# A change to a kernel

A Trainium2 kernel in raw Bass for eight cores. Each change is traced through the code before it is run; then its result is given, and at the end why.

## The inputs

From the reference program:

~~~python
kernel_name = 'mk_prb_d1_jaxref_1024_b3e958'
def setup_inputs(seed: int = 0):
    np.random.seed(seed)
    _w = jnp.asarray
    def _L0_attn_setup():
        import jax, jax.numpy as jnp
        import numpy as np
        EMBED_DIM = 1024
        NUM_HEADS = 16
        HEAD_DIM = EMBED_DIM // NUM_HEADS
        key = jax.random.key(seed)
        k1, k2, k3 = jax.random.split(key, 3)
        B, S, E = (2, 2048, EMBED_DIM)
        x = jax.random.normal(k1, (B, S, E), dtype=jnp.float32)
        w_qkv = jax.random.normal(k2, (3 * E, E), dtype=jnp.float32) * (1.0 / np.sqrt(E))
        w_out = jax.random.normal(k3, (E, E), dtype=jnp.float32) * (1.0 / np.sqrt(E))
        return {'x': x, 'w_qkv': w_qkv, 'w_out': w_out}
    _L0_attn_in = _L0_attn_setup()
    def _L0_ffn_setup():
        import jax, jax.numpy as jnp
        import numpy as np
        B, S, D, H, E, K = (4, 2048, 1024, 4096, 4, 2)
        key = jax.random.key(seed)
        ks = jax.random.split(key, 7)
        s1 = 1.0 / np.sqrt(D)
        s2 = 1.0 / np.sqrt(H)
        return {'x': jax.random.normal(ks[0], (B, S, D), jnp.float32), 'w1': jax.random.uniform(ks[1], (E, D, H), jnp.float32, -s1, s1), 'b1': jax.random.uniform(ks[2], (E, H), jnp.float32, -s1, s1), 'w2': jax.random.uniform(ks[3], (E, H, D), jnp.float32, -s2, s2), 'b2': jax.random.uniform(ks[4], (E, D), jnp.float32, -s2, s2), 'wr': jax.random.uniform(ks[5], (D, E), jnp.float32, -s1, s1), 'br': jax.random.uniform(ks[6], (E,), jnp.float32, -s1, s1)}
    _L0_ffn_in = _L0_ffn_setup()
    _d = {
        "L0_attn_x": _L0_attn_in["x"],
        "L0_attn_w_qkv": _L0_attn_in["w_qkv"],
        "L0_attn_w_out": _L0_attn_in["w_out"],
        "L0_ffn_w1": _L0_ffn_in["w1"],
        "L0_ffn_b1": _L0_ffn_in["b1"],
        "L0_ffn_w2": _L0_ffn_in["w2"],
        "L0_ffn_b2": _L0_ffn_in["b2"],
        "L0_ffn_wr": _L0_ffn_in["wr"],
        "L0_ffn_br": _L0_ffn_in["br"],
    }
    _x0 = _d["L0_attn_x"]
    _d["L0_attn_x"] = jax.random.normal(jax.random.fold_in(jax.random.key(seed), 1), (8, 2048, 1024), dtype=_x0.dtype)
    del _x0
    return _d
~~~

## The kernel

This version passes the check below. Parts that the changes do not touch are left out, as marked.

~~~python
import contextlib
import numpy as np
import concourse.bass as bass
import concourse.mybir as mybir
from concourse.bass_utils import run_bass_kernel_spmd
F32 = mybir.dt.float32
BF16 = mybir.dt.bfloat16
I32 = mybir.dt.int32
AF = mybir.ActivationFunctionType
ALU = mybir.AluOpType
AX = mybir.AxisListType
S = 2048
D = 1024
NE = 4
HID = 4096
NTS = 16
NDC = 8
NPAIR = 8
PITCH = 1152
FULL = 1024
CAP = 1088
ENGINES = ("sync", "gpsimd", "tensor", "vector", "scalar")
class _Plan:
    def __init__(self):
        self.blocks = [{e: [] for e in ENGINES}]
        self.conds = {}
    def brk(self, cond=None):
        self.blocks.append({e: [] for e in ENGINES})
        if cond is not None:
            self.conds[len(self.blocks) - 1] = cond
    def emit(self, eng, fn):
        self.blocks[-1][eng].append(fn)
    def choose(self, cond, arms):
        def two(e, eng, a, b):
            with e.If(cond(eng)):
                for f in a:
                    f(e)
            with e.Else():
                for f in b:
                    f(e)
        for eng in ENGINES:
            a, b = arms[0][eng], arms[1][eng]
            self.emit(eng, lambda e, eng=eng, a=a, b=b: two(e, eng, a, b))
    def run(self, nc):
        for k, blk_ops in enumerate(self.blocks):
            if not any(blk_ops[e] for e in ENGINES):
                continue
            cond = self.conds.get(k)
            def body(e, ops):
                if cond is None:
                    for f in ops:
                        f(e)
                else:
                    with e.If(cond(e)):
                        for f in ops:
                            f(e)
            with nc.Block() as blk:
                for eng, add in (("sync", blk.sync), ("gpsimd", blk.gpsimd), ("tensor", blk.tensor),
                                 ("vector", blk.vector), ("scalar", blk.scalar)):
                    ops = blk_ops[eng]
                    if ops:
                        add(lambda e, ops=ops: body(e, ops))
def build_nc():
    nc = bass.Bass("TRN2", target_bir_lowering=False)
    x_h = nc.dram_tensor("x", [S, D], F32, kind="ExternalInput")
    wqk_h = nc.dram_tensor("wqk", [NPAIR, 128, 2048], F32, kind="ExternalInput")
    wv_h = nc.dram_tensor("wv", [2, 128, 4096], F32, kind="ExternalInput")
    wo_h = nc.dram_tensor("wo", [128, 8192], F32, kind="ExternalInput")
    w1_h = nc.dram_tensor("w1", [NE, D, HID], F32, kind="ExternalInput")
    b1_h = nc.dram_tensor("b1", [NE, HID], F32, kind="ExternalInput")
    w2_h = nc.dram_tensor("w2", [NE, HID, D], F32, kind="ExternalInput")
    b2_h = nc.dram_tensor("b2", [NE, D], F32, kind="ExternalInput")
    wr_h = nc.dram_tensor("wrt", [NE, D], F32, kind="ExternalInput")
    br_h = nc.dram_tensor("br", [NE], F32, kind="ExternalInput")
    y_h = nc.dram_tensor("y", [S, D], F32, kind="ExternalOutput")
    xn_h = nc.dram_tensor("xn_tm", [S, D], BF16, kind="Internal")
    base = (nc.sbuf_base + 31) // 32 * 32
    def at(name, shape, dt, off):
        return nc.alloc_sbuf_tensor_at(name, shape, dt, offset=base + off)
    top = [0]
    def small(name, shape, dt=F32):
        size = 2 if dt == BF16 else 4
        for s in shape[1:]:
            size *= s
        t = at(name, shape, dt, top[0])
        top[0] += (size + 31) // 32 * 32
        return t
# ... lines 88 to 130 left out
    nmxi = small("nmxi", [128, 1], I32)
    nei = small("nei", [128, 4], I32)
# ... lines 133 to 144 left out
    gate_sb = small("gate_sb", [128, 64])
    SMALL = 14080
# ... lines 147 to 176 left out
    gacc = at("gacc", [128, 1024], F32, o_v + 36864)
    c8 = at("c8", [8, 1024], F32, o_p + 16384)
    cst = at("cst", [128, 1024], BF16, o_wp + 6144)
    dst4 = [at(f"dst{i}", [128, 1024], F32, o_cat + 36864 + 4096 * i) for i in range(4)]
    gw = at("gw", [128, 4096], BF16, o_v + 40960)
# ... lines 182 to 187 left out
    def xtile(ts):
        return xt[ts - ts % 2][:, (ts % 2) * 1024:(ts % 2 + 1) * 1024]
    P01 = nc.alloc_psum_tensor("P01", [128, 1024], F32)
    P23 = nc.alloc_psum_tensor("P23", [128, 1024], F32)
    P45 = nc.alloc_psum_tensor("P45", [128, 1024], F32)
    P67 = nc.alloc_psum_tensor("P67", [128, 1024], F32)
    SB = [P01, P23]
    FB = [P67[:, 0:512], P67[:, 512:1024]]
# ... lines 196 to 200 left out
    sem = {n: ctx.enter_context(nc.semaphore(n)) for n in names}
    C = {n: 0 for n in sem}
    P = _Plan()
    def W(eng, s, v):
        if v > 0:
            P.emit(eng, lambda e, s=s, v=v: e.wait_ge(sem[s], v))
    def I(eng, s, fn, n=1):
        if n >= 16 and C[s] > 0:
            W(eng, s, C[s])
        C[s] += n
        v = C[s]
        P.emit(eng, lambda e, fn=fn, s=s, n=n: fn(e).then_inc(sem[s], n))
        return v
    def E(eng, fn):
        P.emit(eng, fn)
    def VD(fn):
        E("vector", fn)
        E("vector", lambda v: v.drain())
# ... lines 219 to 230 left out
    def load_wqk(hp):
        v_wq[hp] = I("gpsimd", f"SWQ{hp % 2}", lambda g: g.dma_start(wp[hp % 2][:], wqk_h.ap()[hp]), 16)
    def load_wv(i):
        I("gpsimd", f"SWV{i}", lambda g: g.dma_start(wv[i][:], wv_h.ap()[i]), 16)
# ... lines 235 to 259 left out
        for e_ in range(NE):
# ... lines 261 to 275 left out
    def bias_columns():
        W("tensor", "SX", v_b1)
        v_t = 0
        for e_ in range(NE):
            v_t = I("tensor", "ST", lambda t, e_=e_: t.transpose(
                P45[0:128, e_ * 32:(e_ + 1) * 32], b1st[0:32, e_ * 128:(e_ + 1) * 128], ident[0:32, 0:32]))
        W("scalar", "ST", v_t)
        return I("scalar", "SS", lambda s: s.activation(b1_sb[:], P45[:, 0:128], AF.Identity))
# ... lines 284 to 292 left out
    mv3 = mv[:].rearrange("p (t c) -> p t c", c=2)
    def group(key, pre, mms, evict):
        def gen():
            b = bank_i[0] % 2
# ... lines 297 to 309 left out
    def qk_group(hp, tt, isq, eng="vector"):
# ... lines 311 to 313 left out
        def pre():
            return [(f"SWQ{hp % 2}", v_wq[hp])] + [xn_ev[ts] for ts in range(tt * 4, tt * 4 + 4)]
        mms = [lambda t, bank, dc=dc: t.matmul(
            bank, w[:, dc * 256 + o:dc * 256 + o + 128],
            xn_fm[:, dc * S + tt * 512:dc * S + (tt + 1) * 512],
            start=(dc == 0), stop=(dc == NDC - 1)) for dc in range(NDC)]
        def evict(bank, v):
            W("vector", "ST", v)
            if hp == 1 and tt == 0:
                W("vector", *u_read[0])
            e = I("vector", "SV", lambda d: d.tensor_copy(dst[:, tt * 512:(tt + 1) * 512], bank))
            (q_ev if isq else k_ev)[(hp, tt)] = ("SV", e)
            return ("SV", e)
        return group(("q" if isq else "k", hp, tt), pre, mms, evict)
    def v_group(half, ts, on_act):
        def pre():
            return [(f"SWV{half}", 16), xn_ev[ts]]
        mms = [lambda t, bank, dc=dc: t.matmul(
            bank, xn_fm[:, dc * S + ts * 128:dc * S + (ts + 1) * 128],
            wv[half][:, dc * 512:(dc + 1) * 512],
            start=(dc == 0), stop=(dc == NDC - 1)) for dc in range(NDC)]
        def evict(bank, v):
            dst = bass.AP(v_sb, (ts * NPAIR + half * 4) * 192,
                          [[NTS * NPAIR * 192, 128], [192, 4], [128, 2], [1, 64]])
            src = bank.rearrange("p (g h c) -> p g h c", g=4, h=2)
            if on_act:
                W("scalar", "ST", v)
                r = ("SS", I("scalar", "SS", lambda s: s.activation(dst, src, AF.Identity)))
            else:
                W("vector", "ST", v)
                r = ("SV", I("vector", "SV", lambda d: d.tensor_copy(dst, src)))
            v_ev[(half, ts)] = r
            return r
        return group(("v", half, ts), pre, mms, evict)
    def run_all(g):
        for _ in g:
            pass
    def logit(ts, k, half):
        if (ts, k, half) == (2, 0, 0):
            W("vector", "SWRB", v_wr)
            W("vector", "SWR", C["SWR"])
            W("vector", "SG", v_c2)
        if half == 0:
            E("vector", lambda v: v.drain())
        E("vector", lambda v: v.scalar_tensor_tensor(
            junk[:, half * 512:(half + 1) * 512], xtile(ts)[:, half * 512:(half + 1) * 512], mv[:, 2 * ts:2 * ts + 1],
            wr_bc[:, k * 1024 + half * 512:k * 1024 + (half + 1) * 512],
            ALU.subtract, ALU.mult,
            accum_out=lraw[:, half * 64 + ts * 4 + k:half * 64 + ts * 4 + k + 1]))
# ... lines 363 to 365 left out
        for ts in (2 * j, 2 * j + 1):
# ... lines 367 to 372 left out
        for ts in (2 * j, 2 * j + 1):
# ... lines 374 to 386 left out
        for ts in (2 * j, 2 * j + 1):
# ... lines 388 to 390 left out
    def norm_rows(ts, v_nm):
        W("scalar", "SS", v_nm)
        if ts >= 4:
            W("scalar", "ST", v_tr[ts - 4])
            W("scalar", f"SXN{ts % 4}", C[f"SXN{ts % 4}"])
        v_xn[ts] = I("scalar", "SS", lambda s: s.activation(
            xnb[ts % 4][:], xtile(ts), AF.Identity, bias=nmr_a[:, ts:ts + 1], scale=r_a[:, ts:ts + 1]))
        W("gpsimd", "SS", v_xn[ts])
        I("gpsimd", f"SXN{ts % 4}", lambda e: e.dma_start(
            xn_h.ap()[ts * 128:(ts + 1) * 128, :], xnb[ts % 4][:]), 16)
    def transpose_in(ts):
        tb = SB[ts % 2]
        W("tensor", "SS", v_xn[ts])
        W("tensor", *trg[ts % 2])
        for dc in range(NDC):
            fn = (lambda t, dc=dc: t.matmul(
                tb[:, dc * 128:(dc + 1) * 128], xnb[ts % 4][:, dc * 128:(dc + 1) * 128],
                identb[:], start=True, stop=True))
            if dc < NDC - 1:
                E("tensor", fn)
            else:
                v_tr[ts] = I("tensor", "ST", fn)
    def transpose_out(ts):
        eng = "vector" if ts % 2 == 0 else "scalar"
        W(eng, "ST", v_tr[ts])
        dst = bass.AP(xn_fm, ts * 128, [[NDC * S, 128], [S, NDC], [1, 128]])
        src = SB[ts % 2][:].rearrange("p (c t) -> p c t", t=128)
        if ts % 2 == 0:
            xn_ev[ts] = ("SV", I("vector", "SV", lambda v: v.tensor_copy(dst, src)))
        else:
            xn_ev[ts] = ("SS", I("scalar", "SS", lambda s: s.activation(dst, src, AF.Identity)))
        trg[ts % 2] = xn_ev[ts]
# ... lines 423 to 460 left out
    def geom(i):
        hp, qt, kb = steps[i]
        jd = max(kb - 4 * qt, 0)
        blocks = [(kb, 128 * jd, 512 - 128 * jd, 0)]
        if jd == 2:
            blocks.append((kb + 1, 384, 128, 256))
        return hp, qt, kb, blocks, blocks[-1][2] + blocks[-1][3]
    def need(key):
        while key not in done:
            fill(1)
    def emit_qk(i):
        hp, qt, kb, blocks, n = geom(i)
# ... lines 473 to 495 left out
        hp, qt, kb, blocks, n = geom(i)
# ... lines 497 to 510 left out
        hp, qt, kb, blocks, n = geom(i)
# ... lines 512 to 538 left out
                last_u[h] = ("SV", I("vector", "SV", lambda v, h=h: v.tensor_copy(
                    u[:, h * 512:(h + 1) * 512], P45[:, h * 512:(h + 1) * 512])))
# ... lines 541 to 548 left out
        eng, s = ("gpsimd", "SG") if hp < 3 else ("vector", "SV")
        def times():
            W(eng, "SS", v_rx)
            W(eng, *copied)
            for h in range(2):
                r = slice(h * 64, h * 64 + 64)
                v_mult[(hp, qt)] = (s, I(eng, s, lambda e, r=r, h=h: e.tensor_tensor(
                    cat[r, hp * S + qt * 512:hp * S + (qt + 1) * 512],
                    u[r, h * 512:(h + 1) * 512], rcp[r, :], ALU.mult)))
            u_read[0] = v_mult[(hp, qt)]
# ... lines 559 to 561 left out
    def fill(n):
        while n > 0 and fq:
            try:
                next(fq[0])
                popped[0] += 1
                n -= 1
            except StopIteration:
                fq.pop(0)
        assert n <= 0 or not fq
    dveq = []
    dveq += [lambda a=a: logit(*a) for a in first_logits]
    for ts in (0, 1, 9, 10, 11, 12, 13, 14, 15, 6, 7, 4, 5):
# ... lines 574 to 578 left out
    def values_2():
        E("vector", lambda v: v.drain())
        W("gpsimd", "SV", I("vector", "SV", lambda v: v.memset(cnt[:, 0:1], 0.0)))
        load_wv(1)
    lgt3 = lgt[:].rearrange("p (t k) -> p t k", k=4)
    rt = {}
    def r_logits():
        E("vector", lambda v: v.drain())
        VD(lambda v: v.tensor_tensor(lgt[:], lraw[:, 0:64], lraw[:, 64:128], ALU.add))
        VD(lambda v: v.tensor_tensor(lgt3, lgt3, bass.AP(r_a, 0, [[16, 128], [1, 16], [0, 4]]), ALU.mult))
        VD(lambda v: v.tensor_tensor(lgt3, lgt3, bass.AP(br_bc, 0, [[4, 128], [0, 16], [1, 4]]), ALU.add))
    def r_max():
        VD(lambda v: v.tensor_reduce(m1a[:], lgt3, AX.X, ALU.max))
        v_d = I("vector", "SV", lambda v: v.tensor_tensor(
            g2a[:].rearrange("p (t k) -> p t k", k=4), lgt3,
            bass.AP(m1a, 0, [[16, 128], [1, 16], [0, 4]]), ALU.subtract))
        W("scalar", "SV", v_d)
        rt["ex"] = I("scalar", "SS", lambda s: s.activation(exa[:], g2a[:], AF.Exp))
# ... lines 597 to 600 left out
    def r_cmp():
        E("vector", lambda v: v.tensor_tensor(cmpa4, l_j, l_e, ALU.is_gt))
        VD(lambda v: v.tensor_tensor(cmpb4, l_j, l_e, ALU.is_equal))
        VD(lambda v: v.tensor_tensor(cmpb4, cmpb4, bass.AP(lowt, 0, [[16, 128], [0, 16], [4, 4], [1, 4]]),
                                     ALU.mult))
        VD(lambda v: v.tensor_tensor(cmpa[:], cmpa[:], cmpb[:], ALU.add))
    def r_mask():
        VD(lambda v: v.tensor_reduce(cnt[:], cmpa[:].rearrange("p (q j) -> p q j", j=4), AX.X, ALU.add))
        VD(lambda v: v.tensor_single_scalar(mask2[:], cnt[:], 1.5, ALU.is_le))
    def r_gate():
        W("vector", "SS", rt["ex"])
        VD(lambda v: v.tensor_tensor(g2a[:], exa[:], mask2[:], ALU.mult))
        VD(lambda v: v.tensor_reduce(Sa[:], g2a[:].rearrange("p (t k) -> p t k", k=4), AX.X, ALU.add))
        VD(lambda v: v.reciprocal(rSa[:], Sa[:]))
    def r_gate2():
        VD(lambda v: v.tensor_tensor(
            agate[:].rearrange("p (t k) -> p t k", k=4), g2a[:].rearrange("p (t k) -> p t k", k=4),
            bass.AP(rSa, 0, [[16, 128], [1, 16], [0, 4]]), ALU.mult))
        coef3 = coef[:].rearrange("p (t k) -> p t k", k=8)
        E("vector", lambda v: v.memset(coef3[:, :, 4:8], 1.0))
        E("vector", lambda v: v.memset(coefT[:], 0.0))
        rt["coef"] = I("vector", "SV", lambda v: v.tensor_scalar(
            coef3[:, :, 0:4], agate[:].rearrange("p (t k) -> p t k", k=4), -1.0, 1.0, ALU.mult, ALU.add))
        fq.insert(1 if fq else 0, rank_group())
# ... lines 625 to 641 left out
    def r_cum():
        E("vector", lambda v: v.drain())
        E("vector", lambda v: v.tensor_copy(tid_f[:], tid_i[:]))
        VD(lambda v: v.tensor_copy(cumA[:], totf[:]))
        bufs = [cumA, cumB]
        for lev in range(4):
            d = 4 << lev
            src, dst = bufs[lev % 2], bufs[(lev + 1) % 2]
            E("vector", lambda v, src=src, dst=dst, d=d: v.tensor_copy(dst[:, 0:d], src[:, 0:d]))
            VD(lambda v, src=src, dst=dst, d=d: v.tensor_tensor(
                dst[:, d:64], src[:, d:64], src[:, 0:64 - d], ALU.add))
# ... lines 653 to 668 left out
    def r_pos():
        VD(lambda v: v.tensor_copy(posi[:], posf[:]))
        VD(lambda v: v.tensor_single_scalar(posi[:], posi[:], 7, ALU.arith_shift_right))
        VD(lambda v: v.tensor_copy(hib[:], posi[:]))
        VD(lambda v: v.scalar_tensor_tensor(lob[:], hib[:], -128.0, posf[:], ALU.mult, ALU.add))
        for tt in range(4):
            fq.insert(1 if fq else 0, coef_group(tt))
    def r_hot():
        W("vector", "SG", v_c2)
        VD(lambda v: v.tensor_tensor(
            hot[:].rearrange("p (q t) -> p q t", t=16), bass.AP(hib, 0, [[64, 128], [1, 64], [0, 16]]),
            bass.AP(iotb, 0, [[128, 128], [0, 64], [1, 16]]), ALU.is_equal))
    def r_split():
        VD(lambda v: v.tensor_copy(g1b[:], agate[:]))
        VD(lambda v: v.tensor_tensor(cumA[:], agate[:], g1b[:], ALU.subtract))
        VD(lambda v: v.tensor_copy(g2b[:], cumA[:]))
        VD(lambda v: v.tensor_tensor(cumB[:], cumA[:], g2b[:], ALU.subtract))
        VD(lambda v: v.tensor_copy(g3b[:], cumB[:]))
# ... lines 687 to 701 left out
    def r_low(e_, k):
        if k == 0:
            E("vector", lambda v: v.drain())
            if e_ >= 2:
                need(("oh", e_ - 2))
                W("vector", "ST", v_oh[e_ - 2])
        rt[("low", e_)] = I("vector", "SV", lambda v: v.tensor_tensor(
            ohA[e_ % 2][:, k * 512:(k + 1) * 512].rearrange("p (s m) -> p s m", m=128),
            bass.AP(iotb, 0, [[128, 128], [0, 4], [1, 128]]),
            bass.AP(lob, k * 16 + e_, [[64, 128], [4, 4], [0, 128]]), ALU.is_equal))
        if k == 3:
            fq.insert(1 if fq else 0, oh_group(e_))
    def oh_group(e_):
        def pre():
            return [("SV", rt[("low", e_)])]
        mms = [lambda t, bank, ts=ts: t.matmul(
            bank[:, 0:80], ohA[e_ % 2][:, ts * 128:(ts + 1) * 128],
            ohB[:, (ts * 4 + e_) * 80:(ts * 4 + e_ + 1) * 80],
            start=(ts == 0), stop=(ts == 15)) for ts in range(16)]
        def evict(bank, v):
            v_oh[e_] = v
            W("vector", "ST", v)
# ... lines 724 to 764 left out
    v_xr, v_yst, v_oe = {}, {}, {}
    def load_xr(ts):
        b = ts % 3
        if ts >= 3:
            W("sync", f"SY{b}", v_yst[ts - 3])
        v_xr[ts] = I("sync", f"SXR{b}", lambda e: e.dma_start(
            xr[b][:], x_h.ap()[ts * 128:(ts + 1) * 128, :]), 16)
    def store_y(ts, e):
        W("sync", "SV", e)
        v_yst[ts] = I("sync", f"SY{ts % 3}", lambda s: s.dma_start(
            y_h.ap()[ts * 128:(ts + 1) * 128, :], xr[ts % 3][:]), 16)
        if ts + 3 < NTS:
            load_xr(ts + 3)
    def o_group(ts, half):
        def pre():
            return [("SWO", 16), v_mult[(NPAIR - 1, ts // 4)]]
        mms = [lambda t, bank, ec=ec: t.matmul(
            bank, cat[:, ec * S + ts * 128:ec * S + (ts + 1) * 128],
            wo[:, ec * 1024 + half * 512:ec * 1024 + (half + 1) * 512],
            start=(ec == 0), stop=(ec == NDC - 1)) for ec in range(NDC)]
        def evict(bank, v):
            if half == 0:
                W("vector", f"SXR{ts % 3}", v_xr[ts])
            W("vector", "ST", v)
            e = I("vector", "SV", lambda d: d.tensor_tensor(
                xr[ts % 3][:, half * 512:(half + 1) * 512], bank,
                xr[ts % 3][:, half * 512:(half + 1) * 512], ALU.add))
            if half == 1:
                store_y(ts, e)
            return ("SV", e)
        return group(("o", ts, half), pre, mms, evict)
    w1v, w2v, xgv = {}, {}, {}
    def emit_w1(step, b):
        e_, u = divmod(step, 2)
        w1v[(step, b)] = I("gpsimd", f"SWA{b}", lambda g: g.dma_start(
            w1b[b][:].rearrange("p (dc hh) -> p dc hh", hh=512),
            w1_h.ap()[e_, :, u * 2048 + b * 512:u * 2048 + (b + 1) * 512]
            .rearrange("(dc p) hh -> p dc hh", p=128)), 16)
    def emit_w2(step, b):
        e_, u = divmod(step, 2)
        r0 = u * 2048 + b * 512
        w2v[(step, b)] = I("gpsimd", f"SWB{b}", lambda g: g.dma_start(
            w2b[b][:].rearrange("p (hc d2) -> p hc d2", d2=1024),
            w2_h.ap()[e_, r0:r0 + 512, :].rearrange("(hc p) d2 -> p hc d2", p=128)), 16)
    def gather(q, t, buf, free=0):
        W("gpsimd", "SXT", free)
        W("gpsimd", *u_read[0])
        return I("gpsimd", f"SGA{t}", lambda g: g.indirect_dma_start(
            buf[:], None, xn_h.ap(), bass.IndirectOffsetOnAxis(idx_sb[:, q:q + 1], 0)), 16)
    def transpose_rows(t, buf, v_ga):
        W("sync", f"SGA{t}", v_ga)
        C["SXT"] += 16
        E("sync", lambda s: s.dma_start_transpose(
            bass.AP(xg, t * 128, [[8 * PITCH, 128], [PITCH, 8], [1, 128]]), buf[:]).then_inc(sem["SXT"], 16))
    ne_reg = {}
    pair_fill = {hp: [] for hp in range(NPAIR)}
    for hp in range(NPAIR - 1):
        a = []
        for tt in range(4):
            a += [qk_group(hp + 1, tt, False), qk_group(hp + 1, tt, True)]
        if 1 <= hp <= 3:
            vs = [v_group(1, ts, False) for ts in ((), range(0, 5), range(5, 10), range(10, 16))[hp]]
            a = [x for q in range(4) for x in a[2 * q:2 * q + 2] + vs[q:q + 1]] + vs[4:]
        if hp == 0:
            late = []
            for ts in range(12, 16):
                late.append(v_group(0, ts, False))
            a = [qk_group(0, 2, False), qk_group(0, 2, True)] + late + \
                [qk_group(0, 3, False), qk_group(0, 3, True)] + a
        pair_fill[hp] = [(x, 8) for x in a]
    def cost(i):
        hp, qt, kb, blocks, n = geom(i)
        return 0.14 + 2 * n * 0.00095 + (2.0 if kb == 0 else 0.0)
    emit_qk(0)
# ... lines 839 to 843 left out
    for i in range(n_st):
# ... lines 845 to 871 left out
        if hp < NPAIR - 1:
            fill(max(0, int(round(tot * min(1.0, cum / (0.92 * csum_)))) - popped[0]))
        else:
            fill(3 if kb else 10)
# ... lines 876 to 882 left out
        emit_av(i)
        last = kb == 4 * qt + 2
        if hp == 5 and qt == 3 and kb == 8:
            assert not dveq and ("oh", NE - 1) in done
            for eng in ENGINES:
                if eng != "vector":
                    W(eng, "SV", rt["idx"])
                E(eng, lambda e, eng=eng: ne_reg.__setitem__(
                    eng, [e.value_load(nei[0:1, k:k + 1]) for k in range(NE)]))
            W("gpsimd", "SV", rt["idx"])
            for b in range(4):
                W("gpsimd", f"SXN{b}", C[f"SXN{b}"])
        if hp == 6 and kb == 0 and qt != 1 and first_rows:
            W("gpsimd", "SXT", C["SXT"])
            W("gpsimd", "ST", v_av[i])
            for t in first_rows[:4]:
                transpose_rows(t, xstA[t % 4], gather(t, t, xstA[t % 4]))
            del first_rows[:4]
        if hp == NPAIR - 1 and last:
            if qt == 0:
                W("sync", "ST", C["ST"])
# ... lines 904 to 908 left out
                emit_w1(0, 1)
    xgv[0] = C["SXT"]
    pend.pop(0)()
    later.pop(0)()
# ... lines 913 to 915 left out
    W("gpsimd", "ST", C["ST"])
    W("gpsimd", *last_u[1])
    emit_w1(0, 2)
    emit_w1(0, 3)
    for g_ in guard + last_u:
        W("tensor", *g_)
    DENSE = [(6, hc) for hc in (5, 9, 13)] + [(7, hc) for hc in (1, 4, 7, 10, 13)]
    PH = [P45[:, 0:512], P45[:, 512:1024], P67[:, 0:512], P67[:, 512:1024]]
    PY = [P01, P23]
    WIDE = ([(t * 128, 128) for t in (0, 1, 2, 3)] + [(FULL, 64)] + [(t * 128, 128) for t in (4, 5, 6, 7)],
            [(0, 363), (363, 363), (726, 362)])
    EVEN = ([(t * 128, 128) for t in range(8)], [(0, 512), (512, 512)])
    def ffn(slot0, ntiles, first):
        state = {"h": 0, "y": 0, "c": 0, "gw": 0, "gwn": 0, "ts": 0}
        geluv, evict, hblk, ylast, gel = {}, {}, {}, {}, {}
        def tile_q(e_, t):
            return e_ * 16 + slot0 // 128 + t
        def gathers(e_):
            return {t: gather(tile_q(e_, t), t, xstB[t], C["SXT"]) for t in range(ntiles)}
        def transposes(e_, v_ga):
            for t in range(ntiles):
                transpose_rows(t, xstB[t], v_ga[t])
            xgv[e_] = C["SXT"]
        def scatter(e_, t, v_st, part=0):
            W("gpsimd", "SV", v_st)
            if t == 0 and e_ > 0:
                W("gpsimd", "SA0", C["SA0"])
                W("gpsimd", "SA1", C["SA1"])
            if part:
                r = slice(64 * part - 64, 64 * part)
                I("gpsimd", f"SAH{e_}", lambda g: g.indirect_dma_start(
                    y_h.ap(), bass.IndirectOffsetOnAxis(idx_sb[0:64, e_ * 16 + 8:e_ * 16 + 9], 0),
                    yacc[r, t * 1024:(t + 1) * 1024], None, compute_op=ALU.add), 16)
# ... lines 949 to 956 left out
        def emit_h(step, cols):
            e_, u = divmod(step, 2)
            if first and step == 0:
                E("scalar", lambda s: s.activation(hfake[:], b1_sb[:], AF.Gelu))
            if u == 0:
                W("tensor", "SXT", xgv[e_])
            for hc in range(16):
                b = hc // 4
                if hc % 4 == 0:
                    W("tensor", f"SWA{b}", w1v[(step, b)])
                v_g = 0
                for o, n in cols:
                    i = state["h"]
                    state["h"] += 1
                    bank = PH[i % 4]
                    if i - 4 in geluv:
                        W("tensor", "SS", geluv[i - 4])
                    for dc in range(NDC):
                        fn = (lambda t, b=b, hc=hc, dc=dc, o=o, n=n, bank=bank: t.matmul(
# ... lines 976 to 984 left out
                    col = e_ * 32 + u * 16 + hc
                    geluv[i] = I("scalar", "SS", lambda s, hc=hc, o=o, n=n, bank=bank, col=col: s.activation(
                        h_sb[:, hc * PITCH + o:hc * PITCH + o + n],
                        bank[:, 0:n], AF.Gelu, bias=b1_sb[:, col:col + 1]))
                    gel[(step, hc)] = geluv[i]
                if hc % 4 == 3:
                    hblk[(step, b)] = v_g
                if first and (step, hc) in DENSE:
                    dense()
                if first and step == 0 and o_late:
                    o_tile(o_late.pop(0))
                if first and step == 0 and hc % 4 == 1:
                    W("gpsimd", "ST", v_g)
                    W("gpsimd", *u_read[0])
                    emit_w2(0, hc // 4)
                    if hc == 13:
                        load_gw()
        def py_next():
            i = state["y"]
            if i - 2 in evict:
                W("tensor", "SV", evict[i - 2])
            state["y"] += 1
            return i, PY[i % 2]
        def g_rows(mms, add=False):
            i, pt = py_next()
            v_g = 0
            for half in range(2):
                for k, (grp, col, rhs, o, st, sp) in enumerate(mms):
                    fn = (lambda t, grp=grp, col=col, rhs=rhs, o=o, st=st, sp=sp, half=half: t.matmul(
                        pt[32 * grp:32 * grp + 32, half * 512:(half + 1) * 512],
                        bass.AP(hfake, col, [[128, 128], [0, 32]]),
                        rhs[:, o + half * 512:o + (half + 1) * 512], start=st, stop=sp))
                    if half == 1 and k == len(mms) - 1:
                        v_g = I("tensor", "ST", fn)
                    else:
                        E("tensor", fn)
            W("vector", "ST", v_g)
            if add:
                E("vector", lambda v: v.drain())
                evict[i] = I("vector", "SV", lambda v: v.tensor_tensor(gacc[:], pt[:], gacc[:], ALU.add))
            else:
                evict[i] = I("vector", "SV", lambda v: v.tensor_copy(gacc[:], pt[:]))
            return v_g
        def g_sum(e_, v_gacc):
            i, pt = py_next()
            W("tensor", "SV", v_gacc)
            v_g = 0
            for half in range(2):
                v_g = I("tensor", "ST", lambda t, half=half: t.matmul(
                    pt[0:8, half * 512:(half + 1) * 512], sel[:, e_ * 8:e_ * 8 + 8],
                    gacc[:, half * 512:(half + 1) * 512], start=True, stop=True))
            W("vector", "ST", v_g)
            if not state["c"]:
                W("vector", "SB2", 16)
            state["c"] = 1
            E("vector", lambda v: v.drain())
            evict[i] = I("vector", "SV", lambda v: v.tensor_tensor(c8[:], pt[0:8, :], c8[:], ALU.add))
        def o_tile(ts):
            i, pt = py_next()
            W("tensor", *v_mult[(NPAIR - 1, ts // 4)])
            v_o = 0
            for ec in range(NDC):
                for half in range(2):
                    fn = (lambda t, ec=ec, half=half: t.matmul(
                        pt[:, half * 512:(half + 1) * 512],
                        cat[:, ec * S + ts * 128:ec * S + (ts + 1) * 128],
                        wo[:, ec * 1024 + half * 512:ec * 1024 + (half + 1) * 512],
                        start=(ec == 0), stop=(ec == NDC - 1)))
                    if ec == NDC - 1 and half == 1:
                        v_o = I("tensor", "ST", fn)
                    else:
                        E("tensor", fn)
            W("vector", f"SXR{ts % 3}", v_xr[ts])
            W("vector", "ST", v_o)
            evict[i] = I("vector", "SV", lambda v: v.tensor_tensor(
                xr[ts % 3][:], pt[:], xr[ts % 3][:], ALU.add))
            store_y(ts, evict[i])
        def c_init():
            for b in range(3):
                W("vector", f"SY{b}", C[f"SY{b}"])
            E("vector", lambda v: v.memset(cst[:], 0.0))
            v_c8 = I("vector", "SV", lambda v: v.memset(c8[:], 0.0))
            W("sync", "SV", v_c8)
            I("sync", "SB2", lambda e: e.dma_start(c8[4:8, :], b2_h.ap()), 16)
            for b in range(3):
                W("gpsimd", f"SY{b}", C[f"SY{b}"])
        def load_gw():
            c = state["gwn"]
            if c == 8:
                return
            state["gwn"] += 1
            W("gpsimd", "ST", state["gw"])
            state["gwv"] = I("gpsimd", "SGW", lambda g: g.dma_start(
                gw[:].rearrange("p (hc d) -> p hc d", d=1024),
                w2_h.ap()[NE - 1, c * 512:(c + 1) * 512, :]
                .rearrange("(hc p) d -> p hc d", p=128)), 16)
        def c_final():
            E("vector", lambda v: v.drain())
            VD(lambda v: v.tensor_copy(cst[0:8, :], c8[:]))
            E("vector", lambda v: v.tensor_tensor(cst[32:40, :], c8[:], cst[0:8, :], ALU.subtract))
            state["cst"] = I("vector", "SV", lambda v: v.tensor_copy(cst[64:72, :], cst[0:8, :]))
            W("vector", "SXT", C["SXT"])
        def dense():
            ts = state["ts"]
            state["ts"] += 1
            i, pt = py_next()
            W("tensor", "SV", state["cst"])
            v_g = 0
            for half in range(2):
                v_g = I("tensor", "ST", lambda t, half=half: t.matmul(
                    pt[:, half * 512:(half + 1) * 512], coefT[0:96, ts * 128:(ts + 1) * 128],
                    cst[0:96, half * 512:(half + 1) * 512], start=True, stop=True))
            W("vector", "ST", v_g)
            W("vector", f"SCD{ts % 4}", C[f"SCD{ts % 4}"])
            evict[i] = I("vector", "SV", lambda v: v.tensor_copy(dst4[ts % 4][:], pt[:]))
            if ts == 0:
                W("gpsimd", "SA0", C["SA0"])
                W("gpsimd", "SA1", C["SA1"])
            W("gpsimd", "SV", evict[i])
            I("gpsimd", f"SCD{ts % 4}", lambda g: g.dma_start(
                y_h.ap()[ts * 128:(ts + 1) * 128, :], dst4[ts % 4][:], accum_op=ALU.add), 16)
        def last_tile(t):
            i, pt = py_next()
            q = tile_q(NE - 1, t)
            for half in range(2):
                c = slice(half * 512, (half + 1) * 512)
                v_y = 0
                for hc in range(16):
                    fn = (lambda tt, hc=hc, c=c: tt.matmul(
                        pt[:, c], h_sb[:, hc * PITCH + t * 128:hc * PITCH + t * 128 + 128],
                        w2b[hc // 4][:, (hc % 4) * 1024 + c.start:(hc % 4) * 1024 + c.stop],
                        start=(hc == 0), stop=(hc == 15)))
                    if hc == 15:
                        v_y = I("tensor", "ST", fn)
                    else:
                        E("tensor", fn)
                W("vector", "ST", v_y)
                yc = yacc[:, t * 1024 + half * 512:t * 1024 + (half + 1) * 512]
                evict[i] = I("vector", "SV", lambda v, c=c, yc=yc: v.scalar_tensor_tensor(
                    yc, pt[:, c], gate_sb[:, q:q + 1], yc, ALU.mult, ALU.add))
                W("gpsimd", "SV", evict[i])
                I("gpsimd", f"SAL{half}", lambda g, half=half, yc=yc: g.indirect_dma_start(
                    y_h.ap().rearrange("s (h c) -> (s h) c", h=2),
                    bass.IndirectOffsetOnAxis(idx2[:, half:half + 1], 0), yc, None, compute_op=ALU.add), 16)
        def emit_y(step, tiles):
            e_, u = divmod(step, 2)
            v_ga = 0
            last = len(tiles) - 1
            if first and step == 0:
                c_init()
            for p, (off, rows) in enumerate(tiles):
                t = off // 128
                if first and step < 6 and p == 1:
                    g_rows([(b, e_ * 32 + u * 16 + 4 * b + j, w2b[b], j * 1024, j == 0, j == 3)
                            for j in range(4) for b in range(4)])
                    v_ga = C["SV"]
                if first and step < 4 and p in (4, last):
                    W("tensor", "SGW", state["gwv"])
                    state["gw"] = g_rows([(j, 3 * 32 + (2 * step + (p == last)) * 4 + j, gw, j * 1024, True, True)
                                          for j in range(4)], add=(p == last))
                    v_ga = C["SV"]
                    load_gw()
                if first and step < 6 and p == 2:
                    g_sum(e_, v_ga)
                if first and step == 6 and p < 8:
                    dense()
                if first and step == 7 and p == last:
                    last_tile(t)
                    break
                i, pt = py_next()
                v_y = 0
                for hc in range(16):
                    b = hc // 4
                    if p == 0:
                        W("tensor", "SS", gel[(step, hc)])
                        if hc % 4 == 0:
                            W("tensor", f"SWB{b}", w2v[(step, b)])
                    if rows == 64 and hc % 2 == 0:
                        continue
                    for half in range(2):
                        for k in ((hc,) if rows == 128 else (hc - 1, hc)):
                            r = 0 if rows == 128 else 64 * (k % 2)
                            fn = (lambda tt, b=b, k=k, off=off, rows=rows, r=r, half=half, pt=pt: tt.matmul(
                                pt[r:r + rows, half * 512:(half + 1) * 512],
                                h_sb[:, k * PITCH + off:k * PITCH + off + rows],
                                w2b[b][:, (k % 4) * 1024 + half * 512:(k % 4) * 1024 + (half + 1) * 512],
# ... lines 1171 to 1175 left out
                q = tile_q(e_, t)
                gate = gate_sb[:, q:q + 1] if rows == 128 else gateh[:, e_:e_ + 1]
                W("vector", "ST", v_y)
                if u == 0:
                    if p == 0:
                        W("vector", "SA0", C["SA0"])
                        W("vector", "SA1", C["SA1"])
                    evict[i] = I("vector", "SV", lambda v, t=t, gate=gate, pt=pt: v.tensor_scalar_mul(
                        yacc[:, t * 1024:(t + 1) * 1024], pt[:], gate))
                else:
                    evict[i] = I("vector", "SV", lambda v, t=t, gate=gate, pt=pt: v.scalar_tensor_tensor(
                        yacc[:, t * 1024:(t + 1) * 1024], pt[:], gate,
                        yacc[:, t * 1024:(t + 1) * 1024], ALU.mult, ALU.add))
                    scatter(e_, t, evict[i], int(rows == 64))
                    if len(tiles) == 9 and p == 6:
                        scatter(e_, 8, evict[i - 2], 2)
                ylast[step] = v_y
            if u == 1 and len(tiles) == 9:
                for eng in ("gpsimd", "vector"):
                    W(eng, f"SAH{e_}", C[f"SAH{e_}"])
            if first and step < 4:
                g_sum(NE - 1, v_ga)
            if first and step == 5:
                c_final()
        def expert(e_, tiles, cols):
            for step in (2 * e_, 2 * e_ + 1):
                v_ga = gathers(e_ + 1) if step % 2 == 1 and e_ < NE - 1 else None
                if step:
                    W("gpsimd", "ST", ylast[step - 1])
                    for b in range(4):
                        emit_w2(step, b)
                emit_h(step, cols)
                if v_ga:
                    W("sync", "ST", hblk[(step, 3)])
                    transposes(e_ + 1, v_ga)
                if step < 7:
                    for b in range(4):
                        W("gpsimd", "ST", hblk[(step, b)])
                        emit_w1(step + 1, b)
                emit_y(step, tiles)
        def either(e_):
            kept = (C, state, geluv, evict, hblk, ylast, gel, w1v, w2v, xgv, v_xr, v_yst)
            before, late = [dict(d) for d in kept], list(o_late)
            arms, counts = [], []
            for shape in (WIDE, EVEN):
                for d, old in zip(kept, before):
                    d.clear()
                    d.update(old)
                o_late[:] = late
                main = P.blocks[-1]
                P.blocks[-1] = {e: [] for e in ENGINES}
                expert(e_, *shape)
                arms.append(P.blocks[-1])
                counts.append(dict(C))
                P.blocks[-1] = main
            for s in C:
                if s == f"SAH{e_}":
                    continue
                C[s] = max(c[s] for c in counts)
                for arm, c in zip(arms, counts):
                    if c[s] < C[s]:
                        eng = {"ST": "tensor", "SS": "scalar", "SV": "vector"}[s]
                        arm[eng].append(lambda e, s=s, n=C[s] - c[s]: e.drain().then_inc(sem[s], n))
            P.choose(lambda eng: ne_reg[eng][e_] > FULL, arms)
            state["h"] = state["y"] = 0
            geluv.clear()
            geluv.update({k: C["SS"] for k in range(-4, 0)})
            evict.clear()
            evict.update({k: C["SV"] for k in range(-2, 0)})
            ylast[2 * e_ + 1] = C["ST"]
        if not first:
            for b in range(4):
                emit_w1(0, b)
            v_ga = gathers(0)
            transposes(0, v_ga)
            for b in range(4):
                emit_w2(0, b)
        for e_ in range(NE):
            if first:
                either(e_)
            else:
                expert(e_, *EVEN)
        for k in ("SA0", "SA1", "SAL0", "SAL1"):
            W("gpsimd", k, C[k])
    ffn(0, PITCH // 128, True)
    P.brk(lambda e: e.value_load(nmxi[0:1, 0:1]) > CAP)
    v_z = 0
    for e_ in range(NE):
        v_z = I("vector", "SV", lambda v, e_=e_: v.memset(gate_sb[0:64, e_ * 16 + 8:e_ * 16 + 9], 0.0))
    W("vector", "SV", v_z)
    ffn(FULL, (S - FULL) // 128, False)
    P.run(nc)
    return nc, ctx
_CACHE = {}
def kernel(L0_attn_x, L0_attn_w_qkv, L0_attn_w_out, L0_ffn_w1, L0_ffn_b1,
           L0_ffn_w2, L0_ffn_b2, L0_ffn_wr, L0_ffn_br):
    if "nc" not in _CACHE:
        _CACHE["nc"] = build_nc()
    nc, _ctx = _CACHE["nc"]
# ... lines 1275 to 1296 left out
~~~

## The check

Each version is built for the chip and then run in the instruction-level simulator with its race detector on. The run must end, and the outputs must be finite and agree with the reference within bounds. A version can fail by a data race, a semaphore race, a deadlock, NaN or inf, wrong values, a read of memory that it has not written, or a refusal by the build. The simulator fills memory that was never written with NaN and refuses most reads of bytes that still belong to an earlier tile.

## Change 1, to the kernel above

~~~diff
--- before.py
+++ after.py
@@ -35,9 +35,10 @@
             with e.If(cond(eng)):
                 for f in a:
                     f(e)
-            with e.Else():
-                for f in b:
-                    f(e)
+            if b:
+                with e.Else():
+                    for f in b:
+                        f(e)
         for eng in ENGINES:
             a, b = arms[0][eng], arms[1][eng]
             self.emit(eng, lambda e, eng=eng, a=a, b=b: two(e, eng, a, b))
@@ -888,7 +889,7 @@
                 if eng != "vector":
                     W(eng, "SV", rt["idx"])
                 E(eng, lambda e, eng=eng: ne_reg.__setitem__(
-                    eng, [e.value_load(nei[0:1, k:k + 1]) for k in range(NE)]))
+                    eng, [e.value_load(t) for t in [nei[0:1, k:k + 1] for k in range(NE)] + [nmxi[0:1, 0:1]]]))
             W("gpsimd", "SV", rt["idx"])
             for b in range(4):
                 W("gpsimd", f"SXN{b}", C[f"SXN{b}"])
@@ -919,15 +920,15 @@
     emit_w1(0, 3)
     for g_ in guard + last_u:
         W("tensor", *g_)
-    DENSE = [(6, hc) for hc in (5, 9, 13)] + [(7, hc) for hc in (1, 4, 7, 10, 13)]
+    DENSE = [(6, hc) for hc in (5, 9, 13)] + [(7, hc) for hc in (0, 2, 4, 6, 8, 11)]
     PH = [P45[:, 0:512], P45[:, 512:1024], P67[:, 0:512], P67[:, 512:1024]]
     PY = [P01, P23]
     WIDE = ([(t * 128, 128) for t in (0, 1, 2, 3)] + [(FULL, 64)] + [(t * 128, 128) for t in (4, 5, 6, 7)],
             [(0, 363), (363, 363), (726, 362)])
     EVEN = ([(t * 128, 128) for t in range(8)], [(0, 512), (512, 512)])
     def ffn(slot0, ntiles, first):
-        state = {"h": 0, "y": 0, "c": 0, "gw": 0, "gwn": 0, "ts": 0}
-        geluv, evict, hblk, ylast, gel = {}, {}, {}, {}, {}
+        state = {"h": 0, "y": 0, "a": 0, "c": 0, "gw": 0, "gwn": 0, "ts": 0}
+        geluv, evict, auxev, hblk, ylast, gel = {}, {}, {}, {}, {}, {}
         def tile_q(e_, t):
             return e_ * 16 + slot0 // 128 + t
         def gathers(e_):
@@ -960,6 +961,8 @@
                 E("scalar", lambda s: s.activation(hfake[:], b1_sb[:], AF.Gelu))
             if u == 0:
                 W("tensor", "SXT", xgv[e_])
+            if auxev:
+                W("tensor", "SV", max(auxev.values()))
             for hc in range(16):
                 b = hc // 4
                 if hc % 4 == 0:
@@ -989,6 +992,8 @@
                     gel[(step, hc)] = geluv[i]
                 if hc % 4 == 3:
                     hblk[(step, b)] = v_g
+                if first and 1 <= step < 4 and hc == 8:
+                    load_gw()
                 if first and (step, hc) in DENSE:
                     dense()
                 if first and step == 0 and o_late:
@@ -1005,8 +1010,14 @@
                 W("tensor", "SV", evict[i - 2])
             state["y"] += 1
             return i, PY[i % 2]
+        def aux_next():
+            i = state["a"]
+            if i - 2 in auxev:
+                W("tensor", "SV", auxev[i - 2])
+            state["a"] += 1
+            return i, (P45, P67)[i % 2]
         def g_rows(mms, add=False):
-            i, pt = py_next()
+            i, pt = aux_next()
             v_g = 0
             for half in range(2):
                 for k, (grp, col, rhs, o, st, sp) in enumerate(mms):
@@ -1021,12 +1032,12 @@
             W("vector", "ST", v_g)
             if add:
                 E("vector", lambda v: v.drain())
-                evict[i] = I("vector", "SV", lambda v: v.tensor_tensor(gacc[:], pt[:], gacc[:], ALU.add))
+                auxev[i] = I("vector", "SV", lambda v: v.tensor_tensor(gacc[:], pt[:], gacc[:], ALU.add))
             else:
-                evict[i] = I("vector", "SV", lambda v: v.tensor_copy(gacc[:], pt[:]))
+                auxev[i] = I("vector", "SV", lambda v: v.tensor_copy(gacc[:], pt[:]))
             return v_g
         def g_sum(e_, v_gacc):
-            i, pt = py_next()
+            i, pt = aux_next()
             W("tensor", "SV", v_gacc)
             v_g = 0
             for half in range(2):
@@ -1038,7 +1049,7 @@
                 W("vector", "SB2", 16)
             state["c"] = 1
             E("vector", lambda v: v.drain())
-            evict[i] = I("vector", "SV", lambda v: v.tensor_tensor(c8[:], pt[0:8, :], c8[:], ALU.add))
+            auxev[i] = I("vector", "SV", lambda v: v.tensor_tensor(c8[:], pt[0:8, :], c8[:], ALU.add))
         def o_tile(ts):
             i, pt = py_next()
             W("tensor", *v_mult[(NPAIR - 1, ts // 4)])
@@ -1084,10 +1095,10 @@
             E("vector", lambda v: v.tensor_tensor(cst[32:40, :], c8[:], cst[0:8, :], ALU.subtract))
             state["cst"] = I("vector", "SV", lambda v: v.tensor_copy(cst[64:72, :], cst[0:8, :]))
             W("vector", "SXT", C["SXT"])
-        def dense():
+        def dense(aux=False):
             ts = state["ts"]
             state["ts"] += 1
-            i, pt = py_next()
+            i, pt = aux_next() if aux else py_next()
             W("tensor", "SV", state["cst"])
             v_g = 0
             for half in range(2):
@@ -1096,11 +1107,12 @@
                     cst[0:96, half * 512:(half + 1) * 512], start=True, stop=True))
             W("vector", "ST", v_g)
             W("vector", f"SCD{ts % 4}", C[f"SCD{ts % 4}"])
-            evict[i] = I("vector", "SV", lambda v: v.tensor_copy(dst4[ts % 4][:], pt[:]))
+            ev = (auxev if aux else evict)
+            ev[i] = I("vector", "SV", lambda v: v.tensor_copy(dst4[ts % 4][:], pt[:]))
             if ts == 0:
                 W("gpsimd", "SA0", C["SA0"])
                 W("gpsimd", "SA1", C["SA1"])
-            W("gpsimd", "SV", evict[i])
+            W("gpsimd", "SV", ev[i])
             I("gpsimd", f"SCD{ts % 4}", lambda g: g.dma_start(
                 y_h.ap()[ts * 128:(ts + 1) * 128, :], dst4[ts % 4][:], accum_op=ALU.add), 16)
         def last_tile(t):
@@ -1134,6 +1146,8 @@
                 c_init()
             for p, (off, rows) in enumerate(tiles):
                 t = off // 128
+                if p == 1:
+                    W("tensor", "SS", geluv[state["h"] - 1])
                 if first and step < 6 and p == 1:
                     g_rows([(b, e_ * 32 + u * 16 + 4 * b + j, w2b[b], j * 1024, j == 0, j == 3)
                             for j in range(4) for b in range(4)])
@@ -1143,11 +1157,12 @@
                     state["gw"] = g_rows([(j, 3 * 32 + (2 * step + (p == last)) * 4 + j, gw, j * 1024, True, True)
                                           for j in range(4)], add=(p == last))
                     v_ga = C["SV"]
-                    load_gw()
+                    if p == 4:
+                        load_gw()
                 if first and step < 6 and p == 2:
                     g_sum(e_, v_ga)
-                if first and step == 6 and p < 8:
-                    dense()
+                if first and step == 6 and 0 < p < 8:
+                    dense(True)
                 if first and step == 7 and p == last:
                     last_tile(t)
                     break
@@ -1214,7 +1229,7 @@
                         emit_w1(step + 1, b)
                 emit_y(step, tiles)
         def either(e_):
-            kept = (C, state, geluv, evict, hblk, ylast, gel, w1v, w2v, xgv, v_xr, v_yst)
+            kept = (C, state, geluv, evict, auxev, hblk, ylast, gel, w1v, w2v, xgv, v_xr, v_yst)
             before, late = [dict(d) for d in kept], list(o_late)
             arms, counts = [], []
             for shape in (WIDE, EVEN):
@@ -1237,7 +1252,8 @@
                         eng = {"ST": "tensor", "SS": "scalar", "SV": "vector"}[s]
                         arm[eng].append(lambda e, s=s, n=C[s] - c[s]: e.drain().then_inc(sem[s], n))
             P.choose(lambda eng: ne_reg[eng][e_] > FULL, arms)
-            state["h"] = state["y"] = 0
+            state["h"] = state["y"] = state["a"] = 0
+            auxev.clear()
             geluv.clear()
             geluv.update({k: C["SS"] for k in range(-4, 0)})
             evict.clear()
@@ -1255,15 +1271,29 @@
                 either(e_)
             else:
                 expert(e_, *EVEN)
-        for k in ("SA0", "SA1", "SAL0", "SAL1"):
-            W("gpsimd", k, C[k])
+        if not first:
+            W("gpsimd", "SA0", C["SA0"])
+            W("gpsimd", "SA1", C["SA1"])
+    def overflow():
+        for eng in ENGINES:
+            for s in C:
+                if not s.startswith("SAH"):
+                    W(eng, s, C[s])
+        v_z = 0
+        for e_ in range(NE):
+            v_z = I("vector", "SV", lambda v, e_=e_: v.memset(gate_sb[0:64, e_ * 16 + 8:e_ * 16 + 9], 0.0))
+        W("vector", "SV", v_z)
+        ffn(FULL, (S - FULL) // 128, False)
     ffn(0, PITCH // 128, True)
-    P.brk(lambda e: e.value_load(nmxi[0:1, 0:1]) > CAP)
-    v_z = 0
-    for e_ in range(NE):
-        v_z = I("vector", "SV", lambda v, e_=e_: v.memset(gate_sb[0:64, e_ * 16 + 8:e_ * 16 + 9], 0.0))
-    W("vector", "SV", v_z)
-    ffn(FULL, (S - FULL) // 128, False)
+    total = dict(C)
+    main = P.blocks[-1]
+    P.blocks[-1] = {e: [] for e in ENGINES}
+    overflow()
+    more = P.blocks[-1]
+    P.blocks[-1] = main
+    P.choose(lambda eng: ne_reg[eng][NE] > CAP, (more, {e: [] for e in ENGINES}))
+    for k in ("SA0", "SA1", "SAL0", "SAL1", "SCD0", "SCD1", "SCD2", "SCD3"):
+        W("gpsimd", k, total[k])
     P.run(nc)
     return nc, ctx
 _CACHE = {}
~~~

### Trace

**1. Hunks in order.**
- `two`: the Else is emitted only if `b` is non-empty.
- Register load: adds `nmxi[0:1, 0:1]` as a fifth value on each engine.
- `DENSE`: the step 7 list grows from five entries to six.
- `state["a"]` and `auxev` are new.
- `emit_h`: waits for `max(auxev.values())` if `auxev` is non-empty. `load_gw` runs at hc == 8 of steps 1 to 3.
- `aux_next`: alternates P45 and P67. `g_rows`, `g_sum` and `dense(True)` move to it from P01/P23.
- `emit_y`: waits for the last gelu at p == 1. `load_gw` runs only at p == 4. Step 6 dense runs for 0 < p < 8.
- `either`: `auxev` is kept across arms, then cleared, and `a` is zeroed.
- Tail: the conditional block becomes a `choose` with waits in front, and gpsimd also waits for SCD0 to SCD3.

**2. Else and registers.** With `b` empty, an engine not taking the branch runs nothing, as intended. The five loads follow `W(eng, "SV", rt["idx"])` on every engine except vector. Are the bytes of `nmxi` written by then? Its writer is in left-out lines, so the order cannot be shown or denied here. `ne_reg[eng][NE]` is index 4, the new value.

**3. Dense count.** The old total was 8 at step 6's `emit_y`, 3 at step 6's `emit_h` and 5 at step 7, which makes 16. The new total is 7 + 3 + 6 = 16, so ts runs 0..15 and every row tile of y is added once. The first dense, at (6,5), uses `py_next`, which waits for the seeded `evict[-2] = C["SV"]`. That covers `state["cst"]` from either arm.

**4. gw chunks.** Step 0 loads chunk 0 at hc 13. `g_rows` at p == 4 reads it, and chunk 1 is loaded and then read at the last p. Steps 1, 2 and 3 load chunks 2, 4 and 6 at hc 8 and chunks 3, 5 and 7 at p == 4. That is 1 + 4 + 3 = 8 loads, with each chunk index matching `2 * step + (p == last)`. Could the step 2 load overwrite chunk 3 early, since `state["gw"]` comes from the EVEN arm and WIDE has other ST counts? Earlier on the gpsimd queue stands `W("gpsimd", "ST", ylast[step - 1])`, with ylast seeded to the maximal `C["ST"]`. That count is reached only after the earlier arm's matmuls, so the buffer is free.

**5. From emit_h into aux.** PH[0], PH[1] are the halves of P45, and PH[2], PH[3] those of P67. Gelu reads them on ScalarE. In `emit_y`, p == 1 emits `W("tensor", "SS", geluv[state["h"] - 1])` before the first `g_rows`. SS increments come from in-order ScalarE instructions, so the last gelu implies all earlier ones. Aux writes therefore begin on drained banks.

**6. Within aux.** For steps 0 and 1, each step makes five aux uses:
- `g_rows` at p 1
- `g_sum` at p 2
- `g_rows` at p 4
- `g_rows` at the last p
- the trailing `g_sum(NE - 1, v_ga)`

The indices are 0..4 and 5..9, even on P45 and odd on P67. Index i waits for `auxev[i - 2]`. Index 5 uses P67 after step 1's `emit_h`; that `emit_h` waited for the maximum of `auxev`, and p == 1 waits for its gelus. This part is ordered.

**7. From aux into the next emit_h, same expert.** `emit_h(1, ...)` sees `auxev` holding 0..4 and waits for SV at the value of `auxev[4]`. That covers the read of P45 by index 4.

**8. From aux into emit_h across experts.** The last aux use of expert 0 is index 9, P67. Tensor writes `pt[0:8, ...]` in both banks, then VectorE runs `auxev[i] = I(... tensor_tensor(c8[:], pt[0:8, :], c8[:], ALU.add))`. After the arms, `either` runs `auxev.clear()`. Unlike `evict`, it is not seeded with `C["SV"]`. At `emit_h(2, ...)`, `if auxev:` is false, so the SV wait is absent.

Do other tensor waits cover it?
- `xgv[1]` is an SXT value, raised by transposes issued before step 1's `emit_y`.
- `SWA{b}` for step 2 was issued by gpsimd before step 1's `emit_y`, after waiting for `hblk`.
- The seeded `geluv[-2] = C["SS"]` orders ScalarE only.
- The arm equaliser drains and increments on its own engine. It gives tensor no wait on vector.

The left-out lines inside `emit_h` sit between the matmul arguments and the gelu, so none is claimed.

**9. Concrete collision.** In EVEN, step 2 has i = 0, 1 at hc 0 on P45 and i = 2 at hc 1 on P67[:, 0:512]. In WIDE, i = 2 falls at hc 0. Was P45 itself drained? Index 9's `W("tensor", "SV", v_gacc)` covers index 8's evict, so i = 0, 1 are ordered. For i = 2 no SV wait follows the final `g_sum`. The vector queue still owes the last tile's evict (in WIDE, also a wait for SAH0), a drain, and then the read of P67 partitions 0..7. TensorE may write that bank and quadrant meanwhile. The Trainium skill's PSUM page says engines sharing a bank and quadrant must be kept apart by semaphore. Nothing does so here.

**10. Other boundaries.** Expert 1 to 2 repeats it: ten aux uses end on P67. Expert 2 has four aux uses, the last at p == 2 of step 5. Later `py_next` waits on newer SV values cover that read. Inside expert 3, step 7 sees a non-empty `auxev`. Were P01/P23 used as before, `py_next` with the seeded `evict` would have waited; moving `g_sum` took that cover away.

**11. Overflow tail.** The former block boundary is replaced by `W(eng, s, C[s])` on every engine for every semaphore but SAH. The WIDE arm already waits for SAH. Fresh `auxev` and `geluv` start empty behind those waits. The final waits use `total`, so a skipped overflow does not hang them.

**12. Weighing.** Counts, gw loads and the tail close. The missing SV wait at the start of steps 2 and 4 leaves TensorE's write of P67 unordered against VectorE's last aux read. It is on the path of either arm and needs no overflow. Timing may keep the values right, but a race detector looks at order. The forecast is a data race on P67.

Verdict before the run: it fails with a data race (chance of passing: 14 in 100).

### Result

The version failed with a data race.

~~~text
PsumBankConflict: PSUM bank conflict (core 0): PE WRITE(P67) and the earlier DVE READ(P67) both use PSUM bank 6, partitions 0-31, and nothing orders them: the earlier instruction is DVE instruction #643 and engine PE is only synchronized with DVE instructions through #641.
Prior Instruction I-24097 : DVE TensorTensor out=[dt.float32@c8_144_set:[[1024, 8], [1, 1024]]] in=[dt.float32@P67_set:[[1024, 8], [1, 1024]], dt.float32@c8_144_set:[[1024, 8], [1, 1024]]] op=AluOpType.add  update:S[SV]++1
Current Instruction I-11356 :  PE Matmult out=[dt.float32@P67_set:[[1024, 128], [1, 512]]] in=[dt.bfloat16@xg_156_set:[[9216, 128], [1, 512]], dt.bfloat16@w1b0_138_set+128:[[4096, 128], [1, 128]]] start_tensor_calc=True stop_tensor_calc=False tile_size=(128, 128) tile_position=(0, 0) 
~~~

## Trying a fix

Step 8 found it: DVE #643 is `g_sum`'s closing read of P67, the PE write into bank 6 is an `emit_h` matmul, and PE is synchronized only through #641. `auxev.clear()` drops that wait; a seed of `C["SV"]` restores it at every expert boundary.

~~~diff
--- before.py
+++ after.py
@@ -1255,4 +1255,5 @@
             state["h"] = state["y"] = state["a"] = 0
             auxev.clear()
+            auxev.update({k: C["SV"] for k in range(-2, 0)})
             geluv.clear()
             geluv.update({k: C["SS"] for k in range(-4, 0)})
~~~

The seed makes `if auxev:` true at steps 2, 4 and 6, so TensorE waits for the larger arm's SV count, which the equaliser reaches in either arm. That follows every auxiliary read. VectorE's earlier work needs nothing from the next expert, so no deadlock should arise, and keys -2 and -1 suit the zeroed index. The remaining risk is a later fault hidden behind this one, in expert 3's dense tiles or the rewritten tail; both look ordered. Chance of passing: 84 in 100.

The patched version passed the check.

The pass confirms the seed as a cure in the simulator; the patched version was not run on a chip. No part of change 1 is given up. At steps 2 and 4 the wait ends at the last `g_sum` or the equaliser. At step 6 it asks for more than aux needs: step 5's late evicts and `c_final` too, so that overlap is lost. The only other clear of `auxev` that is printed is the `d.clear()` over `kept`, which `d.update(old)` refills at once.

## Why change 1 failed

The deciding rule is in the Trainium skill's PSUM page: two engines must be kept apart by semaphore on one bank and 32-partition quadrant. Before the change, `g_sum` used P01/P23 through `py_next`, whose `evict` is seeded after the arms, and `emit_h` wrote other banks. Per that page an overlap on a chip raises `PSUM_COLLISION`, and the reader mostly gets wrong data. Whether these two accesses would overlap in time on a chip was not tested.

The trace in hindsight. Steps 8 and 9 decided it and hold: the unseeded clear, the last aux use on P67, and the first matmul there with no SV wait before it. The counts of steps 3, 4 and 6 also hold: 16 dense calls, 8 gw loads, ten aux uses. Step 2 left the writer of `nmxi` open on left-out lines; the patched version keeps that load and passes, which settles it for the simulator only. The boundary in step 10, expert 1 to 2, is the same fault, and the one seed covers it as well.

To carry over. When work moves to PSUM banks that another phase also writes, and a build-time dictionary of pending reads is cleared after the branch arms, check that something still orders the next write after the last read: a wait on the writing engine emitted before the clear, a seed of the dictionary afterwards, as its sibling has, or another wait that covers the read.
